# Routed-expert down projection: the first and last expert computed and evacuated in two pieces

A Trainium2 kernel in raw Bass, reviewed for correctness before it was run.

## The reference

~~~python
import numpy as np
import jax
import jax.numpy as jnp
def _softmax(x, axis=-1):
    return jax.nn.softmax(x, axis=axis)
def _gelu(x):
    return jax.nn.gelu(x, approximate=True)
def _silu(x):
    return jax.nn.silu(x)
def _sigmoid(x):
    return jax.nn.sigmoid(x)
def _layernorm(x, axis=-1, eps=1e-05):
    m = jnp.mean(x, axis=axis, keepdims=True)
    v = jnp.var(x, axis=axis, keepdims=True)
    return (x - m) / jnp.sqrt(v + eps)
def _scatter_add(tgt, idx, src, axis=0):
    return tgt.at[idx].add(src)
def _segment_sum(src, seg, n):
    return jax.ops.segment_sum(src, seg, n)
kernel_name = 'mk_seq_preln_d1_jaxref_r8_7ce3b1'
def setup_inputs(seed: int=0):
    np.random.seed(seed)
    _w = jnp.asarray
    def _L0_attn_setup():
        import jax, jax.numpy as jnp
        import numpy as np
        B, T, D, H = (4, 256, 128, 16)
        HEAD_DIM = D // H
        LOCAL_WINDOW = 64
        def _rotate_half(t):
            t1, t2 = jnp.split(t, 2, axis=-1)
            return jnp.concatenate([-t2, t1], axis=-1)
        def _apply_rope(q, k):
            Tq, d = (q.shape[2], q.shape[3])
            half = d // 2
            theta = 1.0 / 10000.0 ** (jnp.arange(half, dtype=jnp.float32) / half)
            pos = jnp.arange(Tq, dtype=jnp.float32)
            freqs = pos[:, None] * theta[None, :]
            freqs = jnp.concatenate([freqs, freqs], axis=-1)
            cos = jnp.cos(freqs)[None, None]
            sin = jnp.sin(freqs)[None, None]
            q = q * cos + _rotate_half(q) * sin
            k = k * cos + _rotate_half(k) * sin
            return (q, k)
        key = jax.random.key(seed)
        k1, k2, k3 = jax.random.split(key, 3)
        x = jax.random.normal(k1, (B, T, D), dtype=jnp.float32)
        Wqkv = jax.random.normal(k2, (D, 3 * D), dtype=jnp.float32) * 0.02
        Wout = jax.random.normal(k3, (D, D), dtype=jnp.float32) * 0.02
        return {'x': x, 'Wqkv': Wqkv, 'Wout': Wout}
    _L0_attn_in = _L0_attn_setup()
    def _L0_ffn_setup():
        import jax, jax.numpy as jnp
        import numpy as np
        B, S, D = (2, 256, 128)
        E, G, K = (32, 8, 4)
        H, SH = (256, 256)
        CAP_FACTOR = 1.25
        def _l2norm(v):
            n = jnp.linalg.norm(v, axis=-1, keepdims=True)
            return v / jnp.maximum(n, 1e-12)
        key = jax.random.key(seed)
        ks = jax.random.split(key, 10)
        x = jax.random.normal(ks[0], (B, S, D), jnp.float32)
        group_centroids = jax.random.normal(ks[1], (G, D), jnp.float32) * 0.02
        expert_centroids = jax.random.normal(ks[2], (E, D), jnp.float32) * 0.02
        bias = jnp.zeros((E,), jnp.float32)
        sd_in = 1.0 / np.sqrt(D).astype(np.float32)
        sd_h = 1.0 / np.sqrt(H).astype(np.float32)
        wg = jax.random.normal(ks[3], (E, D, H), jnp.float32) * sd_in
        wu = jax.random.normal(ks[4], (E, D, H), jnp.float32) * sd_in
        wd = jax.random.normal(ks[5], (E, H, D), jnp.float32) * sd_h
        sg = jax.random.normal(ks[6], (D, SH), jnp.float32) * sd_in
        su = jax.random.normal(ks[7], (D, SH), jnp.float32) * sd_in
        sd_w = jax.random.normal(ks[8], (SH, D), jnp.float32) * sd_h
        return dict(x=x, group_centroids=group_centroids, expert_centroids=expert_centroids, bias=bias, wg=wg, wu=wu, wd=wd, sg=sg, su=su, sd=sd_w)
    _L0_ffn_in = _L0_ffn_setup()
    _d = {'L0_attn_x': _L0_attn_in['x'], 'L0_attn_Wqkv': _L0_attn_in['Wqkv'], 'L0_attn_Wout': _L0_attn_in['Wout'], 'L0_ffn_group_centroids': _L0_ffn_in['group_centroids'], 'L0_ffn_expert_centroids': _L0_ffn_in['expert_centroids'], 'L0_ffn_bias': _L0_ffn_in['bias'], 'L0_ffn_wg': _L0_ffn_in['wg'], 'L0_ffn_wu': _L0_ffn_in['wu'], 'L0_ffn_wd': _L0_ffn_in['wd'], 'L0_ffn_sg': _L0_ffn_in['sg'], 'L0_ffn_su': _L0_ffn_in['su'], 'L0_ffn_sd': _L0_ffn_in['sd']}
    _x0 = _d['L0_attn_x']
    _d['L0_attn_x'] = jax.random.normal(jax.random.fold_in(jax.random.key(seed), 1), (4, 1024, 128), dtype=_x0.dtype)
    del _x0
    return _d
def reference(L0_attn_x, L0_attn_Wqkv, L0_attn_Wout, L0_ffn_group_centroids, L0_ffn_expert_centroids, L0_ffn_bias, L0_ffn_wg, L0_ffn_wu, L0_ffn_wd, L0_ffn_sg, L0_ffn_su, L0_ffn_sd):
    def _L0_attn_ref(x, Wqkv, Wout):
        import jax, jax.numpy as jnp
        import numpy as np
        B, T, D, H = (4, 256, 128, 16)
        HEAD_DIM = D // H
        LOCAL_WINDOW = 64
        def _rotate_half(t):
            t1, t2 = jnp.split(t, 2, axis=-1)
            return jnp.concatenate([-t2, t1], axis=-1)
        def _apply_rope(q, k):
            Tq, d = (q.shape[2], q.shape[3])
            half = d // 2
            theta = 1.0 / 10000.0 ** (jnp.arange(half, dtype=jnp.float32) / half)
            pos = jnp.arange(Tq, dtype=jnp.float32)
            freqs = pos[:, None] * theta[None, :]
            freqs = jnp.concatenate([freqs, freqs], axis=-1)
            cos = jnp.cos(freqs)[None, None]
            sin = jnp.sin(freqs)[None, None]
            q = q * cos + _rotate_half(q) * sin
            k = k * cos + _rotate_half(k) * sin
            return (q, k)
        Bx, Tx, C = x.shape
        h, d, w = (H, HEAD_DIM, LOCAL_WINDOW)
        qkv = x @ Wqkv
        q, k, v = jnp.split(qkv, 3, axis=-1)
        q = q.reshape(Bx, Tx, h, d).transpose(0, 2, 1, 3)
        k = k.reshape(Bx, Tx, h, d).transpose(0, 2, 1, 3)
        v = v.reshape(Bx, Tx, h, d).transpose(0, 2, 1, 3)
        q, k = _apply_rope(q, k)
        idx = jnp.arange(Tx)
        dist = idx[None, :] - idx[:, None]
        allowed = (dist <= 0) & (dist >= -(w - 1))
        scores = jnp.einsum('bhqd,bhkd->bhqk', q, k) / jnp.sqrt(jnp.float32(d))
        scores = jnp.where(allowed[None, None], scores, -jnp.inf)
        weights = jax.nn.softmax(scores, axis=-1)
        out = jnp.einsum('bhqk,bhkd->bhqd', weights, v)
        out = out.transpose(0, 2, 1, 3).reshape(Bx, Tx, C)
        return out @ Wout
    def _L0_ffn_ref(x, group_centroids, expert_centroids, bias, wg, wu, wd, sg, su, sd):
        import jax, jax.numpy as jnp
        import numpy as np
        B, S, D = (2, 256, 128)
        E, G, K = (32, 8, 4)
        H, SH = (256, 256)
        CAP_FACTOR = 1.25
        def _l2norm(v):
            n = jnp.linalg.norm(v, axis=-1, keepdims=True)
            return v / jnp.maximum(n, 1e-12)
        b, s, d = x.shape
        xf = x.reshape(-1, d)
        N = xf.shape[0]
        shared = jax.nn.silu(xf @ sg) * (xf @ su) @ sd
        xn = _l2norm(xf)
        group_scores = xn @ _l2norm(group_centroids).T
        n_top_groups = max(1, G // 2)
        _, top_group_idx = jax.lax.top_k(group_scores, n_top_groups)
        expert_scores = xn @ _l2norm(expert_centroids).T + bias
        expert_to_group = jnp.arange(E) // (E // G)
        sel = jnp.zeros((N, G), xf.dtype).at[jnp.arange(N)[:, None], top_group_idx].set(1.0)
        group_mask = sel[:, expert_to_group]
        masked = expert_scores * group_mask + (1.0 - group_mask) * -1000000000.0
        top_scores, top_idx = jax.lax.top_k(masked, K)
        gates = jax.nn.softmax(top_scores, axis=-1)
        capacity = max(1, int(N / E * K * CAP_FACTOR))
        flat_e = top_idx.reshape(-1)
        flat_g = gates.reshape(-1)
        tok = jnp.repeat(jnp.arange(N), K)
        onehot = jax.nn.one_hot(flat_e, E, dtype=jnp.int32)
        pos = jnp.cumsum(onehot, axis=0)[jnp.arange(N * K), flat_e] - 1
        keep = pos < capacity
        e_s = jnp.where(keep, flat_e, E)
        p_s = jnp.where(keep, pos, 0)
        buf = jnp.zeros((E + 1, capacity, d), xf.dtype).at[e_s, p_s].set(xf[tok])[:E]
        h = jax.nn.silu(jnp.einsum('ecd,edh->ech', buf, wg)) * jnp.einsum('ecd,edh->ech', buf, wu)
        out_e = jnp.einsum('ech,ehd->ecd', h, wd)
        gathered = out_e[flat_e, jnp.minimum(pos, capacity - 1)]
        contrib = gathered * (flat_g * keep.astype(xf.dtype))[:, None]
        routed = jnp.zeros_like(xf).at[tok].add(contrib)
        return (shared + routed).reshape(b, s, d)
    x = L0_attn_x
    x = x + _L0_attn_ref(_layernorm(x, axis=-1), L0_attn_Wqkv, L0_attn_Wout)
    x = x + _L0_ffn_ref(_layernorm(x, axis=-1), L0_ffn_group_centroids, L0_ffn_expert_centroids, L0_ffn_bias, L0_ffn_wg, L0_ffn_wu, L0_ffn_wd, L0_ffn_sg, L0_ffn_su, L0_ffn_sd)
    return x
_drawn_inputs = setup_inputs
def setup_inputs(seed=0):
    import zlib
    import numpy as np
    out = dict(_drawn_inputs(seed))
    spreads = {'L0_ffn_bias': (0.0, 0.1)}
    factors = {}
    for name, (base, spread) in spreads.items():
        noise = np.random.default_rng([zlib.crc32(name.encode()), seed]).standard_normal(out[name].shape)
        drawn = base * np.exp(spread * noise) if base else spread * noise
        out[name] = jnp.asarray(drawn.astype(out[name].dtype))
    for name, factor in factors.items():
        out[name] = (out[name] * factor).astype(out[name].dtype)
    return out
~~~

## The kernel before

This version passed the check below.

Parts that the change does not touch are left out, as marked.

~~~python
from collections import namedtuple
from contextlib import ExitStack
import concourse.bass as bass
from concourse import mybir
F32 = mybir.dt.float32
F32R = mybir.dt.float32r
BF16 = mybir.dt.bfloat16
U32 = mybir.dt.uint32
ALU = mybir.AluOpType
ACT = mybir.ActivationFunctionType
AX = mybir.AxisListType
P = 128
H, DH, WIN = 16, 8, 64
HALF = DH // 2
STRIP = 64
NS = P // STRIP
NG = H // NS
NPART = 6
Q_SLOTS = ((0, 1, 3), (3, 1, 2), (5, 1, 1))
K_SLOTS = ((1, 2, 3), (0, 4, 2), (2, 1, 1))
PEN_ROW = NPART * DH
PW = 2 * P
NX = 4
NU = PW // P * H // 4
NEG = -1e30
NE, NGR, TOPG, TOPK = 32, 8, 4, 4
EPG = NE // NGR
FF = 256
EPS = 1e-5
Tile = namedtuple("Tile", "n half b")
def tile_of(half, b):
    return Tile(2 * half + b, half, b)
def constants(N, T):
    import numpy as np
    cap = max(1, int(N / NE * TOPK * 1.25))
    p = np.arange(P)
    theta = (1.0 / np.float32(10000.0) ** (np.arange(HALF, dtype=np.float32) / np.float32(HALF))).astype(np.float32)
# ... lines 38 to 45 left out
    fields = {
# ... lines 47 to 52 left out
        "pen": np.where(p % STRIP == PEN_ROW, NEG, 0.0)[:, None],
        "numbers": np.tile(np.arange(NE), (P, 1)),
        "first": np.tile(np.arange(NE) * (cap // P), (P, 1)),
        "limit": np.tile((np.arange(NE) + 1) * cap, (P, 1)),
        "pair": ((p[:, None, None] * (N // P) + np.arange(N // P)[None, :, None]) * TOPK + np.arange(TOPK)).reshape(P, -1),
        "cos": np.cos(freq),
        "sin": np.sin(freq) * sign,
    }
    at, where = 0, {}
    for name, a in fields.items():
        where[name] = (at, a.shape[1])
        at += a.shape[1]
    return np.concatenate([np.asarray(a, np.float32) for a in fields.values()], 1), where, cap
def block_kernel(nc, x, w_qkv, w_out, group_c, expert_c, bias, w_g, w_u, w_d, s_g, s_u, s_d, const, out, where, cap):
    BT, T, D = x.shape
    N = BT * T
    NT = N // P
    NP = N // PW
    NSLOT = NE * cap
    ST = cap // P
    ROW = D + 2
    OOB = float(1 << 20)
    QK_SCALE = float(DH) ** -0.5
    CH = cap // 2
    TAB = where["cos"][0]
    NM = N // 512
    DRAIN = 3
    EARLY = 6
    NR = 16
    CSTEPS = 2
    LAST = 3
    SUMS = NT // 2
    PE_SUMS = tuple(range(2, SUMS, 3))
    DVE_SUMS = tuple(q for q in range(SUMS) if q not in PE_SUMS)
    GROUPS = ((0, 2), (2, 4), (4, 12), (12, 20), (20, 28), (28, 32))
    def group_of(n):
        return [g for g, (first, last) in enumerate(GROUPS) if first <= 2 * n < last][0]
    NB = 3
    NZERO = 32
    FILL_ROWS = (0, 64, P)
    NFILL = 16
    FIRST_FILLS = 0
    assert FILL_ROWS[1] * ST >= PW
    assert D == P and cap % P == 0 and NT % 2 == 0 and H * DH == D and T % PW == 0 and T // PW == NX
    x_v = x.rearrange("b (t p) d -> p (b t) d", p=P)
    out_v = out.rearrange("b (t p) d -> p (b t) d", p=P)
    slots_d = nc.dram_tensor("expert_slots", [NSLOT, ROW], F32, kind="Internal").ap()
    pairs_d = nc.dram_tensor("pair_results", [N * TOPK, D], F32, kind="Internal").ap()
    q_d = nc.dram_tensor("rotated_queries", [NP, NPART, DH, NS, NG * PW], BF16, kind="Internal").ap()
    k_d = nc.dram_tensor("rotated_keys", [NP, NPART, DH, NS, NG * (WIN + PW)], BF16, kind="Internal").ap()
    slots_v = slots_d.rearrange("(e p j) c -> e p (j c)", p=P, j=ST)
    pairs_v = pairs_d.rearrange("(p t k) d -> t p (k d)", p=P, k=TOPK)
    with ExitStack() as ctx:
        def sb(name, shape, dt=F32, stack=None):
            return (stack or ctx).enter_context(nc.sbuf_tensor(name, shape, dt))
        def sem(name):
            return ctx.enter_context(nc.semaphore(name))
        bank_pairs = [ctx.enter_context(nc.psum_tensor(f"banks{i}", [P, 2, 512], F32)) for i in range(4)]
        bank = [bank_pairs[i // 2][:, i % 2] for i in range(8)]
        x_all = sb("x_all", [P, NT, D])
        xT_all = sb("xT_all", [P, WIN + N])
        xfT_all = xT_all[:, WIN:WIN + N]
        cst = sb("cst", [P, TAB])
        def field(name):
            at, n = where[name]
            return cst[:, at:at + n]
        ident = field("ident")
        numbers = field("numbers")
# ... lines 121 to 185 left out
        ohp = sb("ohp", [P, 2, TOPK, NE])
        sidx = sb("sidx", [P, NB, 2, TOPK], U32)
        sgw = sb("sgw", [P, FF])
        suw = sb("suw", [P, FF])
        sdw = sb("sdw", [P, 2, D])
        wgu = sb("wgu", [P, 2, 2, FF])
        wdn = sb("wdn", [P, 2, 2, D])
        zero = sb("zero", [P, TOPK * D])
        xg = sb("xg", [P, 2, ST, ROW])
        ypair = sb("ypair", [P, 2, ST, 2])
        yidx = sb("yidx", [P, 2, ST], U32)
        with ExitStack() as attention_only:
            qS = sb("qS", [P, NX, NG, PW], BF16, attention_only)
            kS = sb("kS", [P, NX, NG, WIN + PW], BF16, attention_only)
            pt = sb("pt", [P, NU, 512], F32, attention_only)
            vals = sb("vals", [P, 2, 2, 2, H, 32], F32, attention_only)
        wgu_parts = sb("wgu_parts", [P, 2, 2, 2, FF], F32R)
        xgT_parts = sb("xgT_parts", [P, 2, 2, cap], F32R)
        hact = sb("hact", [P, 2, 2, cap])
        sact = sb("sact", [P, 2, 2, 512])
        yout = sb("yout", [P, 2, ST, D])
        rload = sb("rload", [P, NR, TOPK, D])
        results = [rload[:, 2 * c:2 * c + 2] for c in range(NR // 2)]
        names = """const_loaded tab_loaded x_first x_next x_loaded wqkv_loaded attn_w_loaded w_loaded cent_loaded fill_done zero_done
        zeroed cent_sum cent_len cent_unit centT_done centT_evac casts pick_cast fills swapped strip_fill strip_pen key_lead
        st1_done mv1_done ve1_ready n_pow off1_ready xn_ready xnT_done xnT_evac proj_done rope_c rope_s rope_sum split_hi split_rest split_mid split_lo
        qk_written v_done v_evac v_prev vals_zero p1_scores p1_reduced negm mT_done mT_evac
        p2_scores exp_done pv_done pv_evac pvT_done recip onorm oT_done oT_evac wout_done x1_ready ln2 powers_set w_pow off2_ready unit_ready xf_ready xf_copied
        xfT_done xfT_evac router_done sc_ready route gate_exp gate_done marks_added sel_ready acc_ready pos_done
        pos_read slots slot_ready sh_gu sh_act sh_mul sh_down sh_added
        xgT_done xgT_hi xgT_lo wgu_hi wgu_lo gu_done h_act h_mul down_done y_evac ypair_ready yidx_ready half_sum comb_step sum_done sum_out stored""".split()
        S = namedtuple("Semaphores", names)(*[sem(n) for n in names])
        strips = [sem(f"strips{b}") for b in range(NX)]
        filled = [sem(f"filled{b}") for b in range(len(FILL_ROWS) - 1)]
        dispatched = [sem(f"dispatched{b}") for b in range(NB)]
        wgu_arrived = [sem(f"wgu_arrived{b}") for b in range(2)]
        wdn_arrived = [sem(f"wdn_arrived{b}") for b in range(2)]
        xg_arrived = [sem(f"xg_arrived{b}") for b in range(2)]
        y_sent = [sem(f"y_sent{b}") for b in range(2)]
        r_arrived = [sem(f"r_arrived{b}") for b in range(NR // 2)]
        def wait(eng, s, value):
            if not (isinstance(value, int) and value < 1):
                eng.wait_ge(s, value)
        def hold(eng):
            eng.nop(nofuse=True)
        def attention_steps(step):
            for tau in range(-1, NP + 6):
                step(*[tau - k if 0 <= tau - k < NP else None for k in (-1, 0, 2, 3, 4, 5, 6)])
        def lagged_steps(eng, step, count, ahead):
            FIRST = 3
            LAST = FIRST + (count - 1 - FIRST) // 2 * 2
            lags = range(-1 if ahead else 0, 2)
            def straight(n):
                step(*[tile_of((n - k) // 2, (n - k) % 2) if 0 <= n - k < count else None for k in lags])
            for n in range(-1 if ahead else 0, FIRST):
                straight(n)
            with eng.Fori(0, (LAST - FIRST) // 2) as i:
                for c in range(2):
                    step(*[tile_of(i + (FIRST + c - k) // 2, (FIRST + c - k) % 2) for k in lags])
            for n in range(LAST, count + 1):
                straight(n)
        block = ctx.enter_context(nc.Block())
        @block.sync
        def _(sp):
            sp.dma_start(x_all[:, 0:4, :], x_v[:, 0:4, :]).then_inc(S.x_first, 16)
            sp.dma_start(cst[:, :], const[:, 0:TAB]).then_inc(S.const_loaded, 16)
            sp.dma_start(x_all[:, 4:12, :], x_v[:, 4:12, :]).then_inc(S.x_next, 16)
            sp.dma_start(tabs[:, :, :], const[:, TAB:TAB + 2 * T].rearrange("p (w t) -> p w t", w=2))\
              .then_inc(S.tab_loaded, 16)
            sp.wait_ge(S.wqkv_loaded, 16)
            sp.dma_start(x_all[:, 12:NT, :], x_v[:, 12:NT, :]).then_inc(S.x_loaded, 16)
            def load_wgu(e, c):
                sp.dma_start(wgu[:, c, 0], w_g[e]).then_inc(wgu_arrived[c], 16)
                sp.dma_start(wgu[:, c, 1], w_u[e]).then_inc(wgu_arrived[c], 16)
            def load_wdn(e, c):
                sp.dma_start(wdn[:, c], w_d[e].rearrange("(h p) n -> p h n", p=P)).then_inc(wdn_arrived[c], 16)
            def load_slots(e, c):
                sp.dma_start(xg[:, c].rearrange("p j c -> p (j c)"), slots_v[e]).then_inc(xg_arrived[c], 16)
# ... lines 264 to 267 left out
            def fill_slots(piece):
# ... lines 269 to 272 left out
                sp.dma_start(rows, xg[0:(hi - lo) // 2, :, :, :].rearrange("p r j c -> p (r j c)").unsqueeze(1)
                             .broadcast_to([(hi - lo) // 2, per, 2 * ST * ROW])).then_inc(filled[part], 16)
            def write_part(m, a):
                for w, (to, (first, step, count), lead) in enumerate(((q_d, Q_SLOTS[a], WIN), (k_d, K_SLOTS[a], 0))):
                    if w and a == 0:
                        sp.wait_ge(S.key_lead, m + 1)
                    rows = to[m, first:first + step * (count - 1) + 1:step].rearrange("n d s (g t) -> (d s g) n t", g=NG)
# ... lines 280 to 285 left out
            def next_piece():
                piece = next(pieces, None)
                if piece is None:
                    return
                if piece < 2 * NFILL:
                    fill_slots(piece)
                else:
                    if piece == 2 * NFILL:
                        sp.wait_ge(S.zero_done, 1)
# ... lines 295 to 330 left out
            def reload(e, c):
                sp.wait_ge(S.xgT_done, 2 * (e - 1))
                sp.wait_ge(S.ypair_ready, e - 1)
                load_slots(e, c)
                sp.wait_ge(S.wgu_lo, e - 1)
                load_wgu(e, c)
            def reload_down(e, c):
                sp.wait_ge(S.y_evac, ST * (e - 1))
                load_wdn(e, c)
            reload(2, 0)
# ... lines 341 to 347 left out
            for b in range(2):
                sp.wait_ge(y_sent[b], 16 * ST * (NE // 2))
            sp.wait_ge(S.zeroed, 16 * NZERO)
            pairs_in = pairs_d.rearrange("(p t k) d -> p t (k d)", p=P, k=TOPK)
# ... lines 352 to 357 left out
            for q in range(NR // 2, NT // 2):
                freed = q - NR // 2
                if freed in PE_SUMS:
                    sp.wait_ge(S.sum_done, PE_SUMS.index(freed) + 1)
                else:
                    sp.wait_ge(S.comb_step, CSTEPS * (DVE_SUMS.index(freed) + 1))
                load_results(q)
        @block.gpsimd
        def _(pool):
# ... lines 367 to 503 left out
            def scatter(e, c, more):
                pool.wait_ge(S.yidx_ready, e + 1)
                for j in range(ST):
                    if j == 3 and more:
                        pool.wait_ge(S.h_mul, 4 * e + 8)
                    pool.wait_ge(S.y_evac, ST * e + (j + 1))
                    hold(pool)
                    g.indirect_dma_start(
# ... lines 512 to 520 left out
        def _(act):
# ... lines 522 to 533 left out
            def step(n, f, p, s, w, r, z):
                def exponentials(j, c):
                    if s is not None:
                        wait(act, S.pv_done, 2 * (s - 1) + (j + 1))
                        for st in range(NS):
                            u = 4 * j + NS * c + st
                            act.wait_ge(S.p2_scores, NU * s + (u + 1))
                            a.activation(pt[:, u], bank[2 + st][:, :], ACT.Exp, scale=QK_SCALE).then_inc(S.exp_done, 1)
                def values_out(m, j):
                    if m is not None:
# ... lines 544 to 569 left out
                if r is not None:
                    act.wait_ge(S.off2_ready, r + 1)
                    wait(act, dispatched[r % NB], 16 * 2 * TOPK * (r // NB))
                    for j in range(2):
                        a.activation(xfe[:, r % NB, j, :, 0:D], x_all[:, 2 * r + j:2 * r + j + 1, :].broadcast_to([P, TOPK, D]),
                                     ACT.Identity, bias=off2[:, j:j + 1], scale=pout[:, r % 2, 0, j:j + 1])\
                         .then_inc(S.xf_ready, 1)
                if z is not None:
# ... lines 578 to 592 left out
                if f is not None:
                    lead = parts[:, f % 2, :, 1, 0:WIN]
                    wait(act, S.qk_written, 16 * 6 * (f - 1))
                    if f % NX:
                        act.wait_ge(S.split_lo, f)
                        a.copy(lead, parts[:, 1 - f % 2, :, 1, PW:]).then_inc(S.key_lead, 1)
                    else:
                        if f == 0:
                            act.wait_ge(S.const_loaded, 16)
                        a.copy(lead, field("zero").unsqueeze(2).broadcast_to([P, 3, WIN])).then_inc(S.key_lead, 1)
                    if f == 0:
                        act.wait_ge(S.cent_len, 3)
                        a.activation(cent_sq[:, :], cent[:, :], ACT.Copy, scale=cent_n[:, 2:3]).then_inc(S.cent_unit, 1)
                        act.wait_ge(S.centT_done, 1)
                        a.copy(centT[:, :], bank[0][:, 0:NGR + NE]).then_inc(S.centT_evac, 1)
# ... lines 608 to 621 left out
                values_out(s, 0)
                if r is not None and w != NP - 1:
                    turned_out()
                if w == NP - 1:
# ... lines 626 to 635 left out
                    new = bank[4][:, 0:PW].rearrange("p (j h d) -> p j h d", j=2, h=H)
                    b = p % 2
                    a.copy(vals[:, b, :, 1, :, 0:DH], new).then_inc(S.v_evac, 1)
                    a.copy(vals[WIN:P, b, :, 0, :, 0:DH], new[0:WIN]).then_inc(S.v_evac, 1)
                    a.copy(vals[0:WIN, b, 1, 0, :, 0:DH], new[WIN:P, 0]).then_inc(S.v_evac, 1)
                    if p:
                        act.wait_ge(S.v_evac, 3 * p)
                        a.copy(vals[0:WIN, b, 0, 0, :, 0:DH], vals[WIN:P, 1 - b, 1, 1, :, 0:DH]).then_inc(S.v_prev, 1)
                if s is not None:
                    middle()
                if f == 1:
                    a.copy(pick[:, :, :], field("head_rows").unsqueeze(2).broadcast_to([P, NG, P])).then_inc(S.pick_cast, 1)
                exponentials(1, 1)
                if p is not None:
                    act.wait_ge(S.mT_done, p + 1)
                    wait(act, S.p2_scores, NU * p)
                    a.copy(mT[:, :], bank[7][:, :].bitcast(BF16)[:, 0:PW]).then_inc(S.mT_evac, 1)
            attention_steps(step)
            for m in range(DRAIN, EARLY):
                shared_silu(m)
            def expert_step(en, e, ed):
                def silu(ch):
                    for h in range(2):
                        act.wait_ge(S.gu_done, 8 * e.n + (4 * ch + 2 * h + 1))
                        a.activation(hact[:, e.b, h, ch * CH:(ch + 1) * CH], bank[2 + h][:, 0:CH], ACT.Silu)\
                         .then_inc(S.h_act, 1)
                if en is not None:
                    act.wait_ge(wgu_arrived[en.b], 32 * (en.half + 1))
                    wait(act, S.gu_done, 8 * (en.n - 1))
                    a.copy(wgu_parts[:, en.b, 0], wgu[:, en.b]).then_inc(S.wgu_hi, 1)
                if e is not None:
                    wait(act, S.down_done, e.n - 1)
                    silu(0)
                if ed is not None:
                    act.wait_ge(S.down_done, ed.n + 1)
                    wait(act, y_sent[ed.b], 16 * ST * ed.half)
                    act.wait_ge(S.ypair_ready, ed.n + 1)
                    hold(act)
                    for j in range(ST):
                        a.activation(yout[:, ed.b, j], bank[6 + j // 4][:, j % 4 * D:(j % 4 + 1) * D], ACT.Copy,
                                     scale=ypair[:, ed.b, j, 1:2]).then_inc(S.y_evac, 1)
                if e is not None:
                    silu(1)
            lagged_steps(act, expert_step, NE, True)
            for m in range(EARLY, NM):
                shared_silu(m)
            for q in range(SUMS):
                xp = x_all[:, 2 * q:2 * q + 2, :]
                if q in PE_SUMS:
                    i = PE_SUMS.index(q)
                    act.wait_ge(S.sum_done, i + 1)
                    a.copy(xp, bank[4 + i % 2][:, 0:2 * D].rearrange("p (t d) -> p t d", t=2)).then_inc(S.sum_out, 1)
                    act.wait_ge(S.sum_out, i + 1)
                else:
                    act.wait_ge(S.comb_step, CSTEPS * (DVE_SUMS.index(q) + 1))
                act.dma_start(out_v[:, 2 * q:2 * q + 2, :], xp).then_inc(S.stored, 16)
            act.wait_ge(S.stored, 16 * SUMS)
        @block.tensor
        def _(pe):
            mm = nc.tensor.matmul
            pe.wait_ge(S.const_loaded, 16)
            pe.wait_ge(S.wqkv_loaded, 16)
            def shared_gate_up(m, halves=(0, 1)):
                if m == 0 and 0 in halves:
                    pe.wait_ge(S.w_loaded, 16 * 3)
                    pe.wait_ge(S.p1_reduced, NU * NP)
                    pe.wait_ge(S.exp_done, NU * NP)
                pe.wait_ge(S.xfT_evac, 2 * m + 2)
                for h in halves:
                    cols = slice(h * P, (h + 1) * P)
                    wait(pe, S.sh_act, 2 * m + (h - 1) if m else 0)
                    mm(bank[h][:, :], sgw[:, cols], xfT_all[:, m * 512:(m + 1) * 512], start=True, stop=True).then_inc(S.sh_gu, 1)
                    wait(pe, S.sh_mul, 2 * m + (h - 1) if m else 0)
                    mm(bank[2 + h][:, :], suw[:, cols], xfT_all[:, m * 512:(m + 1) * 512], start=True, stop=True)\
                      .then_inc(S.sh_gu, 1)
            def shared_down(m):
# ... lines 712 to 717 left out
                for j in range(4):
                    for h in range(2):
                        last = mm(bank[6 + m % 2][:, j * D:(j + 1) * D], sact[:, m % 2, h, j * P:(j + 1) * P], sdw[:, h, :],
                                  start=(h == 0), stop=(h == 1))
                last.then_inc(S.sh_down, 1)
            def step(n, f, p, s, w, r, z):
                def first_scores(j, c):
# ... lines 725 to 733 left out
                    for st in range(NS):
                        rows = slice(STRIP * st, STRIP * (st + 1))
                        for hb in range(2):
                            mm(bank[st][hb * WIN:(hb + 1) * WIN, :].rearrange("p (c j) -> p c j", c=4),
                               ident_b[rows, rows], maskq_b[rows, :].unsqueeze(1).broadcast_to([STRIP, 4, P]),
                               start=True, stop=False, skip_group_check=True)
                    for i in range(4):
                        for st in range(NS):
                            rows = slice(STRIP * st, STRIP * (st + 1))
                            for hb in range(2):
                                at = j * P + hb * WIN
                                last = mm(bank[st][hb * WIN:(hb + 1) * WIN, i * P:(i + 1) * P],
                                          qS[rows, p % NX, 4 * c + i, at:at + WIN],
                                          kS[rows, p % NX, 4 * c + i, at:at + P],
# ... lines 748 to 750 left out
                def second_scores(j, c):
# ... lines 752 to 759 left out
                    for st in range(NS):
                        rows = slice(STRIP * st, STRIP * (st + 1))
                        mm(bank[2 + st][:, :].rearrange("p (c j) -> p c j", c=4), maskq_b[rows, :],
                           eye2_b[rows, :].unsqueeze(1).broadcast_to([STRIP, 4, P]),
                           start=True, stop=False, skip_group_check=True)
                    for i in range(4):
                        for st in range(NS):
                            rows = slice(STRIP * st, STRIP * (st + 1))
                            mm(bank[2 + st][:, i * P:(i + 1) * P], pick[rows, 4 * c + i, :], mT[rows, j * P:(j + 1) * P],
                               start=False, stop=False, skip_group_check=True)
                    for i in range(4):
                        for hb in range(2):
                            for st in range(NS):
                                rows = slice(STRIP * st, STRIP * (st + 1))
                                at = j * P + hb * WIN
                                last = mm(bank[2 + st][:, i * P + hb * WIN:i * P + (hb + 1) * WIN],
                                          kS[rows, s % NX, 4 * c + i, at:at + P],
                                          qS[rows, s % NX, 4 * c + i, at:at + WIN], start=False,
                                          stop=(i == 3 and hb == 1), skip_group_check=True)
                                if i == 3 and hb == 1:
                                    last.then_inc(S.p2_scores, 1)
# ... lines 781 to 864 left out
                if z is not None:
# ... lines 866 to 873 left out
                    for k in range(TOPK):
                        last = mm(both[:, 1], ones_b[:, :], oh[:, 0, k], start=False, stop=(k == TOPK - 1),
                                  skip_group_check=True)
                    last.then_inc(S.pos_done, 1)
# ... lines 878 to 881 left out
                if r == NP - 1:
                    shared_down(0)
                    shared_gate_up(1, (1,))
                if f is not None and s is not None:
                    projection_swapped()
                if p is not None:
                    first_scores(0, 1)
                if f is not None and s is not None:
                    projection()
                if s is not None:
# ... lines 892 to 906 left out
                if w is not None:
                    pe.wait_ge(S.oT_evac, w + 1)
                    for j in range(2):
                        last = mm(bank[7][:, PW + j * D:PW + (j + 1) * D], oT[:, j * P:(j + 1) * P], wout[:, :],
                                  start=True, stop=True)
                    last.then_inc(S.wout_done, 1)
# ... lines 913 to 920 left out
                if p is not None:
# ... lines 922 to 926 left out
                    for j in range(2):
                        at = WIN + p * PW + j * P
                        last = mm(bank[4][:, j * D:(j + 1) * D], xT_all[:, at:at + P], wqkv[:, 2 * D:3 * D],
                                  start=True, stop=True)
                    last.then_inc(S.v_done, 1)
                if p is not None:
                    first_scores(1, 1)
                if r is not None and w != NP - 1:
                    routed()
                if r == NP - 1:
# ... lines 937 to 941 left out
                if p is not None:
                    pe.wait_ge(S.negm, 2 * p + 2)
                    if w is not None:
                        pe.wait_ge(S.x1_ready, w + 1)
                    for j in range(2):
                        last = nc.tensor.transpose(bank[7][:, :].bitcast(BF16)[:, j * P:(j + 1) * P],
                                                   mp[:, j].rearrange("p s c -> p (s c)"), ident_b[:, :])
                    last.then_inc(S.mT_done, 1)
            attention_steps(step)
            for m in range(DRAIN, EARLY):
                shared_gate_up(m)
                shared_down(m - 1)
            shared_down(EARLY - 1)
            pe.wait_ge(S.sh_act, 2 * EARLY)
            pe.wait_ge(S.sh_mul, 2 * EARLY)
            pe.wait_ge(S.sh_added, EARLY)
            pe.wait_ge(S.pos_read, NP)
            pe.wait_ge(S.sc_ready, NP)
            def expert_step(en, e, ed):
                def gate_up(ch):
                    for h in range(2):
                        for w in range(2):
                            wait(pe, (S.h_act, S.h_mul)[w],
                                 4 * e.n + (2 * ch + h - 1) if not isinstance(e.n, int) or e.n else 2 * ch + h - 1)
                            for wp, xp in ((0, 0), (0, 1), (1, 0)):
                                last = mm(bank[2 + 2 * w + h][:, 0:CH],
                                          wgu_parts[:, e.b, wp, w, h * P:(h + 1) * P],
                                          xgT_parts[:, e.b, xp, ch * CH:(ch + 1) * CH],
                                          start=(wp + xp == 0), stop=(wp == 1))
                            last.then_inc(S.gu_done, 1)
                if en is not None:
                    pe.wait_ge(xg_arrived[en.b], 16 * (en.half + 1))
                    wait(pe, S.xgT_lo, 2 * en.n)
                    for j in range(ST):
                        tt = nc.tensor.transpose(bank[j // 4][:, j % 4 * P:(j % 4 + 1) * P], xg[:, en.b, j, 0:D],
                                                 ident[:, :])
                        if j == 3 or j == ST - 1:
                            tt.then_inc(S.xgT_done, 1)
                if e is not None:
                    pe.wait_ge(S.wgu_hi, e.n + 1)
                    pe.wait_ge(S.wgu_lo, e.n + 1)
                    pe.wait_ge(S.xgT_lo, 2 * e.n + 2)
                    gate_up(0)
                if ed is not None:
                    pe.wait_ge(wdn_arrived[ed.b], 16 * (ed.half + 1))
                    pe.wait_ge(S.h_mul, 4 * ed.n + 4)
                    wait(pe, S.y_evac, ST * ed.n)
                    for j in range(ST):
                        for h in range(2):
                            last = mm(bank[6 + j // 4][:, j % 4 * D:(j % 4 + 1) * D],
                                      hact[:, ed.b, h, j * P:(j + 1) * P], wdn[:, ed.b, h, :],
                                      start=(h == 0), stop=(h == 1))
                    last.then_inc(S.down_done, 1)
                if e is not None:
                    gate_up(1)
            lagged_steps(pe, expert_step, NE, True)
            pe.wait_ge(S.h_act, 4 * NE)
            pe.wait_ge(S.h_mul, 4 * NE)
            pe.wait_ge(S.y_evac, ST * NE)
            for m in range(EARLY, NM):
                shared_gate_up(m)
                if m > EARLY:
                    shared_down(m - 1)
            shared_down(NM - 1)
            pe.wait_ge(S.sh_added, NM)
            for i, q in enumerate(PE_SUMS):
                c = q % (NR // 2)
                pe.wait_ge(r_arrived[c], 16 * (q // (NR // 2) + 1))
                wait(pe, S.sum_out, i - 1)
                to = bank[4 + i % 2][:, 0:2 * D].rearrange("p (t d) -> p t d", t=2)
                mm(to, ident, x_all[:, 2 * q:2 * q + 2, :], start=True, stop=False)
                for k in range(TOPK):
                    last = mm(to, ident, results[c][:, :, k], start=False, stop=(k == TOPK - 1))
                last.then_inc(S.sum_done, 1)
        @block.vector
        def _(dve):
            v = nc.vector
            v.memset(ones_b[:, :], 1.0).then_inc(S.casts, 1)
            def statistics(first, last):
                for t in range(first, last):
                    v.bn_stats(st1[:, t], x_all[:, t, :]).then_inc(S.st1_done, 1)
                for t in range(first, last):
                    dve.wait_ge(S.st1_done, t + 1)
                    hold(dve)
                    v.bn_aggr(mv1[:, t], st1[:, t]).then_inc(S.mv1_done, 1)
            def variances(group):
# ... lines 1028 to 1069 left out
            def step(n, f, p, s, w, r, z):
# ... lines 1071 to 1088 left out
                def rotate():
# ... lines 1090 to 1092 left out
                    if f == 1:
                        dve.wait_ge(S.x_loaded, 16)
                    group = GROUPS[f + 2] if f < 2 else None
                    if f == 0:
                        statistics(group[0], group[0] + 5)
# ... lines 1098 to 1207 left out
                def mark():
                    dve.wait_ge(S.route, 16 * r + 14)
                    wait(dve, S.pos_done, r)
                    wait(dve, S.marks_added, 3 * r - 2 if r <= NP - LAST else 0)
                    v.tensor_tensor(oh[:, :, :, :], numbers.unsqueeze(1).unsqueeze(1).broadcast_to([P, 2, TOPK, NE]),
                                    ei8[:, :, 0:TOPK].unsqueeze(3).broadcast_to([P, 2, TOPK, NE]), ALU.is_equal)\
# ... lines 1214 to 1315 left out
            def combine(i, q):
# ... lines 1317 to 1320 left out
                two = results[c]
                v.tensor_tensor(two[:, :, 0:2], two[:, :, 0:2], two[:, :, 2:TOPK], ALU.add).then_inc(S.half_sum, 1)
                xp = x_all[:, 2 * q:2 * q + 2, :]
                for k in range(2):
                    dve.wait_ge(S.half_sum, i + 1)
                    if k:
                        dve.wait_ge(S.comb_step, CSTEPS * i + 1)
                    v.tensor_tensor(xp, xp, two[:, :, k], ALU.add).then_inc(S.comb_step, 1)
            def expert_step(en, e, ed):
                def times_up(ch):
                    for h in range(2):
                        dve.wait_ge(S.h_act, 4 * e.n + (2 * ch + h + 1))
                        dve.wait_ge(S.gu_done, 8 * e.n + (4 * ch + 2 * h + 2))
                        hs = hact[:, e.b, h, ch * CH:(ch + 1) * CH]
                        v.tensor_tensor(hs, hs, bank[4 + h][:, 0:CH], ALU.mult).then_inc(S.h_mul, 1)
                if ed is not None:
                    dve.wait_ge(S.ypair_ready, ed.n + 1)
                    wait(dve, y_sent[ed.b], 16 * ST * ed.half)
                    v.tensor_copy(yidx[:, ed.b], ypair[:, ed.b, :, 0]).then_inc(S.yidx_ready, 1)
                if en is not None:
                    dve.wait_ge(xg_arrived[en.b], 16 * (en.half + 1))
                    wait(dve, S.gu_done, 8 * (en.n - 1))
                    hi, lo = xgT_parts[:, en.b, 0], xgT_parts[:, en.b, 1]
                    halves = ((bank[0], 0, 4 * P), (bank[1], 4 * P, cap))
                    for q, (bk, at, to) in enumerate(halves):
                        dve.wait_ge(S.xgT_done, 2 * en.n + (q + 1))
                        v.tensor_copy(hi[:, at:to], bk[:, 0:to - at]).then_inc(S.xgT_hi, 1)
                    for q, (bk, at, to) in enumerate(halves):
                        dve.wait_ge(S.xgT_hi, 2 * en.n + (q + 1))
                        v.tensor_tensor(lo[:, at:to], bk[:, 0:to - at], hi[:, at:to].bitcast(F32), ALU.subtract)\
                         .then_inc(S.xgT_lo, 1)
                if e is not None:
                    times_up(0)
                if en is not None:
                    dve.wait_ge(S.wgu_hi, en.n + 1)
                    v.tensor_tensor(wgu_parts[:, en.b, 1], wgu[:, en.b], wgu_parts[:, en.b, 0].bitcast(F32),
                                    ALU.subtract).then_inc(S.wgu_lo, 1)
                if e is not None:
                    times_up(1)
                if en is not None:
                    wait(dve, S.yidx_ready, en.n - 1)
                    wait(dve, S.y_evac, ST * (en.n - 1))
                    v.tensor_copy(ypair[:, en.b], xg[:, en.b, :, D:ROW]).then_inc(S.ypair_ready, 1)
            lagged_steps(dve, expert_step, NE, True)
            for m in range(EARLY, NM):
# ... lines 1366 to 1371 left out
_INS = ["L0_attn_x", "L0_attn_Wqkv", "L0_attn_Wout", "L0_ffn_group_centroids", "L0_ffn_expert_centroids",
        "L0_ffn_bias", "L0_ffn_wg", "L0_ffn_wu", "L0_ffn_wd", "L0_ffn_sg", "L0_ffn_su", "L0_ffn_sd"]
def kernel(**inputs):
# ... lines 1375 to 1380 left out
    for name in _INS:
        a = _np.ascontiguousarray(inputs[name])
        arrays[f"in_{name}_dram"] = a
        args.append(nc.dram_tensor(f"in_{name}_dram", a.shape, _mybir.dt.from_np(a.dtype), kind="ExternalInput").ap())
# ... lines 1385 to 1387 left out
    args.append(nc.dram_tensor("constants_dram", const.shape, _mybir.dt.float32, kind="ExternalInput").ap())
    args.append(nc.dram_tensor("out_0_dram", shape, _mybir.dt.float32, kind="ExternalOutput").ap())
# ... lines 1390 to 1393 left out
~~~

## The change

The change shortens the ends of the expert pipeline. For expert 0, the PE computes the first `HEAD` = 2 of 5 slot blocks of the down projection as soon as the first half of the hidden activations is ready, and does the other three one step later. For expert 31, the last step signals after the first two blocks through a new semaphore `down_head`, so ScalarE can scale them out and GpSimd can start scattering while the PE finishes. All experts in between keep the single-piece path.

~~~diff
--- before.py
+++ after.py
@@ -79,8 +79,9 @@
     DRAIN = 3
     EARLY = 6
     NR = 16
     CSTEPS = 2
+    HEAD = 2
     LAST = 3
     SUMS = NT // 2
     PE_SUMS = tuple(range(2, SUMS, 3))
     DVE_SUMS = tuple(q for q in range(SUMS) if q not in PE_SUMS)
@@ -212,9 +213,9 @@
         qk_written v_done v_evac v_prev vals_zero p1_scores p1_reduced negm mT_done mT_evac
         p2_scores exp_done pv_done pv_evac pvT_done recip onorm oT_done oT_evac wout_done x1_ready ln2 powers_set w_pow off2_ready unit_ready xf_ready xf_copied
         xfT_done xfT_evac router_done sc_ready route gate_exp gate_done marks_added sel_ready acc_ready pos_done
         pos_read slots slot_ready sh_gu sh_act sh_mul sh_down sh_added
-        xgT_done xgT_hi xgT_lo wgu_hi wgu_lo gu_done h_act h_mul down_done y_evac ypair_ready yidx_ready half_sum comb_step sum_done sum_out stored""".split()
+        xgT_done xgT_hi xgT_lo wgu_hi wgu_lo gu_done h_act h_mul down_head down_done y_evac ypair_ready yidx_ready half_sum comb_step sum_done sum_out stored""".split()
         S = namedtuple("Semaphores", names)(*[sem(n) for n in names])
         strips = [sem(f"strips{b}") for b in range(NX)]
         filled = [sem(f"filled{b}") for b in range(len(FILL_ROWS) - 1)]
         dispatched = [sem(f"dispatched{b}") for b in range(NB)]
@@ -227,8 +228,10 @@
             if not (isinstance(value, int) and value < 1):
                 eng.wait_ge(s, value)
         def hold(eng):
             eng.nop(nofuse=True)
+        def first_of(tile):
+            return isinstance(tile.n, int) and tile.n == 0
         def attention_steps(step):
             for tau in range(-1, NP + 6):
                 step(*[tau - k if 0 <= tau - k < NP else None for k in (-1, 0, 2, 3, 4, 5, 6)])
         def lagged_steps(eng, step, count, ahead):
@@ -662,21 +665,34 @@
                 if en is not None:
                     act.wait_ge(wgu_arrived[en.b], 32 * (en.half + 1))
                     wait(act, S.gu_done, 8 * (en.n - 1))
                     a.copy(wgu_parts[:, en.b, 0], wgu[:, en.b]).then_inc(S.wgu_hi, 1)
+                def results_out(ed, tiles):
+                    for j in tiles:
+                        a.activation(yout[:, ed.b, j], bank[6 + j // 4][:, j % 4 * D:(j % 4 + 1) * D], ACT.Copy,
+                                     scale=ypair[:, ed.b, j, 1:2]).then_inc(S.y_evac, 1)
+                if ed is not None and first_of(ed):
+                    act.wait_ge(S.down_done, 1)
+                    results_out(ed, range(HEAD, ST))
                 if e is not None:
                     wait(act, S.down_done, e.n - 1)
                     silu(0)
-                if ed is not None:
-                    act.wait_ge(S.down_done, ed.n + 1)
+                if ed is not None and not first_of(ed):
                     wait(act, y_sent[ed.b], 16 * ST * ed.half)
                     act.wait_ge(S.ypair_ready, ed.n + 1)
+                    if e is None:
+                        act.wait_ge(S.down_head, 2)
+                        hold(act)
+                        results_out(ed, range(HEAD))
+                    act.wait_ge(S.down_done, ed.n + 1)
                     hold(act)
-                    for j in range(ST):
-                        a.activation(yout[:, ed.b, j], bank[6 + j // 4][:, j % 4 * D:(j % 4 + 1) * D], ACT.Copy,
-                                     scale=ypair[:, ed.b, j, 1:2]).then_inc(S.y_evac, 1)
+                    results_out(ed, range(HEAD if e is None else 0, ST))
                 if e is not None:
                     silu(1)
+                if e is not None and first_of(e):
+                    act.wait_ge(S.ypair_ready, 1)
+                    act.wait_ge(S.down_head, 1)
+                    results_out(e, range(HEAD))
             lagged_steps(act, expert_step, NE, True)
             for m in range(EARLY, NM):
                 shared_silu(m)
             for q in range(SUMS):
@@ -968,33 +984,47 @@
                                           wgu_parts[:, e.b, wp, w, h * P:(h + 1) * P],
                                           xgT_parts[:, e.b, xp, ch * CH:(ch + 1) * CH],
                                           start=(wp + xp == 0), stop=(wp == 1))
                             last.then_inc(S.gu_done, 1)
+                def down(tiles):
+                    for j in tiles:
+                        for h in range(2):
+                            last = mm(bank[6 + j // 4][:, j % 4 * D:(j % 4 + 1) * D],
+                                      hact[:, ed.b, h, j * P:(j + 1) * P], wdn[:, ed.b, h, :],
+                                      start=(h == 0), stop=(h == 1))
+                    return last
                 if en is not None:
                     pe.wait_ge(xg_arrived[en.b], 16 * (en.half + 1))
                     wait(pe, S.xgT_lo, 2 * en.n)
                     for j in range(ST):
                         tt = nc.tensor.transpose(bank[j // 4][:, j % 4 * P:(j % 4 + 1) * P], xg[:, en.b, j, 0:D],
                                                  ident[:, :])
                         if j == 3 or j == ST - 1:
                             tt.then_inc(S.xgT_done, 1)
+                if ed is not None and first_of(ed):
+                    pe.wait_ge(S.h_mul, 4)
+                    down(range(HEAD, ST)).then_inc(S.down_done, 1)
                 if e is not None:
                     pe.wait_ge(S.wgu_hi, e.n + 1)
                     pe.wait_ge(S.wgu_lo, e.n + 1)
                     pe.wait_ge(S.xgT_lo, 2 * e.n + 2)
                     gate_up(0)
-                if ed is not None:
+                if ed is not None and not first_of(ed):
                     pe.wait_ge(wdn_arrived[ed.b], 16 * (ed.half + 1))
                     pe.wait_ge(S.h_mul, 4 * ed.n + 4)
-                    wait(pe, S.y_evac, ST * ed.n)
-                    for j in range(ST):
-                        for h in range(2):
-                            last = mm(bank[6 + j // 4][:, j % 4 * D:(j % 4 + 1) * D],
-                                      hact[:, ed.b, h, j * P:(j + 1) * P], wdn[:, ed.b, h, :],
-                                      start=(h == 0), stop=(h == 1))
-                    last.then_inc(S.down_done, 1)
+                    pe.wait_ge(S.y_evac, ST * ed.n)
+                    if e is None:
+                        down(range(HEAD)).then_inc(S.down_head, 1)
+                        down(range(HEAD, ST)).then_inc(S.down_done, 1)
+                    else:
+                        down(range(ST)).then_inc(S.down_done, 1)
                 if e is not None:
                     gate_up(1)
+                if e is not None and first_of(e):
+                    ed = e
+                    pe.wait_ge(wdn_arrived[e.b], 16)
+                    pe.wait_ge(S.h_mul, 2)
+                    down(range(HEAD)).then_inc(S.down_head, 1)
             lagged_steps(pe, expert_step, NE, True)
             pe.wait_ge(S.h_act, 4 * NE)
             pe.wait_ge(S.h_mul, 4 * NE)
             pe.wait_ge(S.y_evac, ST * NE)
~~~

## The check

The check is the build for the chip, then a run in the instruction-level simulator with its race detector on. The run must end, and the outputs must be finite and agree with the reference within bounds. The ways it can end:

A. it passes
B. a data race: two accesses to the same memory (SBUF, PSUM or DRAM) that nothing orders, a PSUM bank conflict among them
C. a semaphore race: a wait that different increments can meet, or an increment or clear that is not ordered with a wait and can change what the wait sees
D. deadlock or hang: instructions wait on each other for ever, whether the build finds the cycle, the simulator stops, or the run times out
E. NaN or inf turns up in an output or on the way
F. wrong values: finite, but they differ from the reference by more than the check allows
G. a read of memory that was never written or still holds another tile's data, or an access out of bounds
H. the build refuses the kernel: no space, an operand or instruction that the hardware rules do not allow, or a check of the builder such as low-precision accumulation
I. the chip stops the program with an error

## The review, before the run

The sizes are N = 4096, cap = 640, ST = 5, CH = 320 and NE = 32. `lagged_steps` calls (en, e, ed) = (0,–,–), (1,0,–), (2,1,0), (3,2,1), then loops over n = 3..30, then (–,31,30) and (–,–,31). `first_of` is true only in the straight steps n = 0 and n = 1. Loop tiles carry a symbolic `n`, so they take the old path.

**Found safe**
- Closure: `ed = e` rebinds the variable of `expert_step` that `down` reads, so the head of tile 0 uses `hact[:, 0]` and `wdn[:, 0]`.
- Head operands: blocks 0 and 1 need `hact` columns 0..255. `pe.wait_ge(S.h_mul, 2)` covers columns 0..319 for both h. ScalarE and VectorE are then writing columns 320..639, which are disjoint. Block 2 straddles column 320 and waits for `h_mul` 4.
- Weights: `wdn_arrived[0]` ≥ 16 precedes the head. The reload of `wdn[:, 0]` waits for `y_evac` 5.
- Counts: `down_head` reaches 1 (tile 0) and 2 (tile 31), and the waits are 1 and 2. `down_done` still rises once per expert. `y_evac` still rises five times per expert in block order, so `scatter` and `reload_down` keep their meaning.
- `ypair[:, 0]`: the head waits for `ypair_ready` 1. VectorE overwrites it only after `y_evac` 5.
- `hact` reuse by expert 2 waits for `down_done` 1, which follows the head in PE order.
- Deadlock: at n = 0 ScalarE issues both `silu` calls before it waits for `down_head`. The PE's head needs only `times_up(0)`. At n = 1 the PE's rest needs `h_mul` 4 from n = 0. No cycle appears.
- Accumulation: each block's group is closed before the next `start=True`. Clearing the written bits does not clear data, and the old code did the same.

**Least trusted: bank 6**

Blocks go to `bank[6 + j // 4]`, so j = 0..3 all share bank 6 and only j = 4 is in bank 7. `HEAD = 2` therefore cuts through the middle of bank 6. The Trainium skill's PSUM page says a TensorE write and a ScalarE read of one bank and quadrant must not coincide, even on different columns. Both new splits break this.

*Expert 31, n = 32.* The PE runs `down(range(HEAD)).then_inc(S.down_head, 1)` and then immediately `down(range(HEAD, ST))`. Its next four matmuls write bank 6, columns 256..511. ScalarE passes `act.wait_ge(S.down_head, 2)` and reads bank 6, columns 0..255. The PE waits for nothing between the two pieces, so the overlap is the purpose of the code.

*Expert 0, n = 0 to 1.* ScalarE's `results_out(e, range(HEAD))` reads bank 6 after `down_head` 1. The PE's rest waits for `xg_arrived[0]` 32, `xgT_lo` 4 and `h_mul` 4.
- `h_mul` 4 depends on `h_act` 4, which ScalarE raises in `silu(1)`, before the head's evacuation.
- `xg_arrived[0]` goes back to `xgT_done` 2 and `ypair_ready` 1.
- `xgT_lo` 4 comes from VectorE at n = 0.

None of these implies `y_evac` ≥ 2. The PE's write of blocks 2 and 3 is unordered with the read of blocks 0 and 1.

The previous version was careful here. ScalarE waited for `down_done` of all five blocks, and the PE waited for `y_evac` before the next five. Elsewhere the code orders disjoint columns of one bank. `pe.wait_ge(S.x1_ready, w + 1)` holds back transposes into the first 128 words of bank 7 until the `wout` results at columns 256..511 have been read. The transposes signal at `j == 3`, exactly at the bank boundary.

A split at four blocks, or a head in its own bank, would keep the engines apart. A PE wait for the head's `y_evac` would also do so for expert 0. The remaining doubt is whether the detector works by bank or only by bytes, since the columns themselves do not overlap.

A 10%, B 82%, C 2%, D 2%, E 0.5%, F 1%, G 0.5%, H 1%, I 1%

Forecast: B

## The result

The version failed with a data race.

~~~text
PsumBankConflict: PSUM bank conflict (core 0): Activation READ(banks3) and the earlier PE WRITE(banks3) both use PSUM bank 6, partitions 0-31, and nothing orders them: the earlier instruction is PE instruction #4648 and engine Activation is only synchronized with PE instructions through #4639. Two engines may not access one 2048-byte PSUM bank within the same 32-partition quadrant at the same time, reads included and whether or not their bytes overlap (here partitions 0-127 on PE and 0-127 on Activation): the bank is one single-ported RAM per partition and the hardware does not arbitrate. On trn2 the NEFF runs to completion and NRT reports TRAINIUM_NC_ERROR_TYPE_PSUM_COLLISION (NRT_EXEC_COMPLETED_WITH_ERR, code 1004), a colliding read can return corrupted data and a colliding Activation or DVE write is mostly dropped; measured for every pairing of a PE write, an Activation read or write and a DVE read or write in one block, clean across quadrants and across banks. Order the two with a semaphore wait, or put them on different banks. (neuron-cc's scheduler fences such pairs, in a pass concourse does not run; Tile serializes the accesses to each PSUM bank.)
Prior Instruction I-8145 :  PE Matmult out=[dt.float32@banks3_set+384:[[1024, 128], [1, 128]]] in=[dt.float32@wdn_set+128:[[512, 128], [1, 128]], dt.float32@hact_set+1024:[[2560, 128], [1, 128]]] start_tensor_calc=False stop_tensor_calc=True tile_size=(128, 128) tile_position=(0, 0) 
Current Instruction I-2545 : ACT Activation wait:S[down_head]>=1 out=[dt.float32@yout_set:[[1280, 128], [1, 128]]] in=[dt.float32@banks3_set:[[1024, 128], [1, 128]], 0, dt.float32@ypair_set+1:[[20, 128], [1, 1]], 0] func=ActivationFunctionType.Copy  update:S[y_evac]++1
~~~

## The repair

A later version passed the same check. Against the failing version:

~~~diff
--- before.py
+++ after.py
@@ -225,18 +225,22 @@
         y_sent = [sem(f"y_sent{b}") for b in range(2)]
         r_arrived = [sem(f"r_arrived{b}") for b in range(NR // 2)]
         def wait(eng, s, value):
             if not (isinstance(value, int) and value < 1):
                 eng.wait_ge(s, value)
         def hold(eng):
             eng.nop(nofuse=True)
         def first_of(tile):
             return isinstance(tile.n, int) and tile.n == 0
+        def result_of(j, split):
+            at = (j if j < HEAD else j - HEAD) if split else j % 4
+            to = bank[7 if j < HEAD else 6] if split else bank[6 + j // 4]
+            return to[:, at * D:(at + 1) * D]
         def attention_steps(step):
             for tau in range(-1, NP + 6):
                 step(*[tau - k if 0 <= tau - k < NP else None for k in (-1, 0, 2, 3, 4, 5, 6)])
         def lagged_steps(eng, step, count, ahead):
             FIRST = 3
             LAST = FIRST + (count - 1 - FIRST) // 2 * 2
             lags = range(-1 if ahead else 0, 2)
             def straight(n):
                 step(*[tile_of((n - k) // 2, (n - k) % 2) if 0 <= n - k < count else None for k in lags])
@@ -660,38 +664,38 @@
                 def silu(ch):
                     for h in range(2):
                         act.wait_ge(S.gu_done, 8 * e.n + (4 * ch + 2 * h + 1))
                         a.activation(hact[:, e.b, h, ch * CH:(ch + 1) * CH], bank[2 + h][:, 0:CH], ACT.Silu)\
                          .then_inc(S.h_act, 1)
                 if en is not None:
                     act.wait_ge(wgu_arrived[en.b], 32 * (en.half + 1))
                     wait(act, S.gu_done, 8 * (en.n - 1))
                     a.copy(wgu_parts[:, en.b, 0], wgu[:, en.b]).then_inc(S.wgu_hi, 1)
-                def results_out(ed, tiles):
+                def results_out(ed, tiles, split=True):
                     for j in tiles:
-                        a.activation(yout[:, ed.b, j], bank[6 + j // 4][:, j % 4 * D:(j % 4 + 1) * D], ACT.Copy,
+                        a.activation(yout[:, ed.b, j], result_of(j, split), ACT.Copy,
                                      scale=ypair[:, ed.b, j, 1:2]).then_inc(S.y_evac, 1)
                 if ed is not None and first_of(ed):
                     act.wait_ge(S.down_done, 1)
                     results_out(ed, range(HEAD, ST))
                 if e is not None:
                     wait(act, S.down_done, e.n - 1)
                     silu(0)
                 if ed is not None and not first_of(ed):
                     wait(act, y_sent[ed.b], 16 * ST * ed.half)
                     act.wait_ge(S.ypair_ready, ed.n + 1)
                     if e is None:
                         act.wait_ge(S.down_head, 2)
                         hold(act)
                         results_out(ed, range(HEAD))
                     act.wait_ge(S.down_done, ed.n + 1)
                     hold(act)
-                    results_out(ed, range(HEAD if e is None else 0, ST))
+                    results_out(ed, range(HEAD if e is None else 0, ST), e is None)
                 if e is not None:
                     silu(1)
                 if e is not None and first_of(e):
                     act.wait_ge(S.ypair_ready, 1)
                     act.wait_ge(S.down_head, 1)
                     results_out(e, range(HEAD))
             lagged_steps(act, expert_step, NE, True)
             for m in range(EARLY, NM):
                 shared_silu(m)
@@ -979,22 +983,22 @@
                         for w in range(2):
                             wait(pe, (S.h_act, S.h_mul)[w],
                                  4 * e.n + (2 * ch + h - 1) if not isinstance(e.n, int) or e.n else 2 * ch + h - 1)
                             for wp, xp in ((0, 0), (0, 1), (1, 0)):
                                 last = mm(bank[2 + 2 * w + h][:, 0:CH],
                                           wgu_parts[:, e.b, wp, w, h * P:(h + 1) * P],
                                           xgT_parts[:, e.b, xp, ch * CH:(ch + 1) * CH],
                                           start=(wp + xp == 0), stop=(wp == 1))
                             last.then_inc(S.gu_done, 1)
-                def down(tiles):
+                def down(tiles, split=True):
                     for j in tiles:
                         for h in range(2):
-                            last = mm(bank[6 + j // 4][:, j % 4 * D:(j % 4 + 1) * D],
+                            last = mm(result_of(j, split),
                                       hact[:, ed.b, h, j * P:(j + 1) * P], wdn[:, ed.b, h, :],
                                       start=(h == 0), stop=(h == 1))
                     return last
                 if en is not None:
                     pe.wait_ge(xg_arrived[en.b], 16 * (en.half + 1))
                     wait(pe, S.xgT_lo, 2 * en.n)
                     for j in range(ST):
                         tt = nc.tensor.transpose(bank[j // 4][:, j % 4 * P:(j % 4 + 1) * P], xg[:, en.b, j, 0:D],
                                                  ident[:, :])
@@ -1010,19 +1014,19 @@
                     gate_up(0)
                 if ed is not None and not first_of(ed):
                     pe.wait_ge(wdn_arrived[ed.b], 16 * (ed.half + 1))
                     pe.wait_ge(S.h_mul, 4 * ed.n + 4)
                     pe.wait_ge(S.y_evac, ST * ed.n)
                     if e is None:
                         down(range(HEAD)).then_inc(S.down_head, 1)
                         down(range(HEAD, ST)).then_inc(S.down_done, 1)
                     else:
-                        down(range(ST)).then_inc(S.down_done, 1)
+                        down(range(ST), False).then_inc(S.down_done, 1)
                 if e is not None:
                     gate_up(1)
                 if e is not None and first_of(e):
                     ed = e
                     pe.wait_ge(wdn_arrived[e.b], 16)
                     pe.wait_ge(S.h_mul, 2)
                     down(range(HEAD)).then_inc(S.down_head, 1)
             lagged_steps(pe, expert_step, NE, True)
             pe.wait_ge(S.h_act, 4 * NE)
~~~

## Which parts matter

Each of these was run through the same check:

- only the part of the repair at lines 234 to 234 (from `def attention_steps(step):`) of the failing version: failed with a data race, as before
- the repair without its part at lines 688 to 688 (from `results_out(ed, range(HEAD if e is None else 0, ST))`) of the failing version: gave wrong values ("output 0 (4, 1024, 128): relative error 2.822e-01 (under 2e-2 is asked for); farthest at (0, 627, 34): 2.9830565452575684 for 1.088918685913086")
- the repair without its part at lines 1019 to 1019 (from `down(range(ST)).then_inc(S.down_done, 1)`) of the failing version: gave wrong values ("output 0 (4, 1024, 128): relative error 2.895e-01 (under 2e-2 is asked for); farthest at (0, 143, 2): -0.48909029364585876 for 1.606029748916626")

## Why

**The fault.** Blocks of the down projection lie at `bank[6 + j // 4][:, j % 4 * D:(j % 4 + 1) * D]`. Blocks 0 to 3 share bank 6 and only block 4 is in bank 7. With `HEAD = 2` the projection of experts 0 and 31 is cut inside bank 6. ScalarE may then read blocks 0 and 1 while the PE writes blocks 2 and 3 of the same bank, and no wait separates them.

**How the message comes about.** The ScalarE instruction carries `wait:S[down_head]>=1`, reads `banks3` at offset 0 and uses `ypair_set+1`. It is block 0 of `results_out(e, range(HEAD))` for expert 0, issued at the end of step n = 0.

The PE instruction writes `banks3_set+384`, which is column 3·128, so block 3. Its operands are `wdn_set+128` (buffer 0, h = 1) and `hact_set+1024` = 640 + 384 (buffer 0, h = 1, block 3).

The numbers agree with this. After expert 0's head, the PE at n = 1 issues five transposes for expert 2, then h = 0 and 1 of block 2, then h = 0 and 1 of block 3. That is 5 + 4 = 9 instructions, and 4648 − 4639 = 9. So #4639 fits the head's last matmul, which raises `down_head`, and #4648 fits block 3, h = 1, of `down(range(HEAD, ST))`. The count assumes that waits get no number of their own.

`down_head` orders ScalarE after the head only. In the other direction, the PE's waits before the rest (`xg_arrived[0]`, `xgT_lo`, and `pe.wait_ge(S.h_mul, 4)`) can all be met before ScalarE has evacuated the head. The first PE wait on `y_evac` in this stretch is expert 1's, at n = 2.

The last step has the same shape. `down(range(HEAD)).then_inc(S.down_head, 1)` is followed at once by `down(range(HEAD, ST))`, while ScalarE is released by `act.wait_ge(S.down_head, 2)`. The tool names only expert 0's pair, so this second conflict is read from the code.

**The repair.** `result_of` with `split` true puts blocks 0 and 1 in bank 7, columns 0 to 255. Blocks 2 to 4 go to bank 6, columns 0 to 383. The calls in `results_out` and `down` make both engines use that layout. ScalarE then reads bank 7 while the PE writes bank 6. This is a cure: the two accesses no longer share a RAM, and the early start is kept. No wait was added.

The definition alone still raced, since nothing calls it.

The other two tested lines keep writer and reader in agreement for experts 1 to 30, which stay in one piece:
- Without `e is None` at line 688, ScalarE reads the split layout while the PE writes the old one. Block 0, for example, is taken from bank 7, which holds block 4. The run gave relative error 2.822e-01.
- Without `False` at line 1019, the PE writes the split layout and ScalarE reads the old one. Block 0 is then taken from bank 6, columns 0 to 127, which hold block 2. The run gave 2.895e-01.

These lines do not remove the race. They are needed because `split=True` is the default.

**Not settled.** The calls of `result_of` inside `results_out` and `down` were not left out one at a time. No run repaired only one of the two experts. Making the PE wait for the head's `y_evac` before the rest of expert 0 would order that pair; this was not run.

## On a chip

Yes, it can, where the two accesses overlap in time: the Trainium skill's PSUM page reports that a TensorE write and a ScalarE read of one bank and quadrant raise `PSUM_COLLISION` even on disjoint columns, with status 1004 and mostly wrong data for the reader. The tool message gives the same status and says that a colliding read can return corrupted data. How often this kernel's timing would bring them together was not measured; in the last step the PE goes straight on to the other blocks, so nothing holds its writes back there.

## The review in hindsight

The forecast was right, and so was the place. The deciding step was turning `bank[6 + j // 4]` into numbers: "`HEAD = 2` therefore cuts through the middle of bank 6". The second step was following each PE wait of step n = 1 back to its source and finding that "None of these implies `y_evac` ≥ 2". The pair it described for expert 0 is the pair the tool named. Its open doubt, whether the detector works by bank or by bytes, is answered by the message: by bank and 32-partition quadrant, whether or not the bytes overlap.

One of its suggested remedies is incomplete. "A split at four blocks" would need `hact` columns 0 to 511 for expert 0's head, but `pe.wait_ge(S.h_mul, 2)` covers only columns 0 to 319. With that one wait ahead of the whole head, it would have to rise to 4, which gives up the start on the first half of the activations. The review's own line that block 2 "straddles column 320" showed this. Its second idea, a head in its own bank, is what the repair does.

## What to carry to other kernels

When one PSUM result is split so that evacuation can start early, work out the bank of each piece. If the cut falls inside a bank, the reader of the first piece and the PE's writes of the second need an order, separate banks or separate 32-partition quadrants, even though their columns differ. A semaphore from writer to reader covers only the first piece; look for what holds back the writer's next piece as well. When the layout is moved for some trips only, check that writer and reader use the same layout on every trip.
